# A change to a kernel

A Trainium2 kernel in raw Bass. Each change is traced through the code before it is run; then its result is given, and at the end why.

## The inputs

From the reference program:

~~~python
kernel_name = 'mk_flamingo_gated_d2_seqx_r8_1630c6'
~~~

The reference program's inputs, by name, type and shape:

~~~text
x: float32 [32, 64, 512]
ctx_4096: float32 [32, 64, 512]
g_xattn: float32 [2]
g_ffn: float32 [2]
L0_xattn_Wq: float32 [512, 512]
L0_xattn_bq: float32 [512]
L0_xattn_Wk: float32 [512, 128]
L0_xattn_bk: float32 [128]
L0_xattn_Wv: float32 [512, 128]
L0_xattn_bv: float32 [128]
L0_xattn_Wo: float32 [512, 512]
L0_xattn_bo: float32 [512]
L0_ffn_gate_w: float32 [16, 512]
L0_ffn_bias: float32 [16]
L0_ffn_Wg: float32 [16, 256, 512]
L0_ffn_Wu: float32 [16, 256, 512]
L0_ffn_Wd: float32 [16, 512, 256]
L0_ffn_Sg: float32 [256, 512]
L0_ffn_Su: float32 [256, 512]
L0_ffn_Sd: float32 [512, 256]
L1_xattn_conv_w: float32 [1, 2, 7]
L1_xattn_bn_gamma: float32 [1]
L1_xattn_bn_beta: float32 [1]
L1_ffn_Wb: float32 [512, 512]
L1_ffn_bias: float32 [512]
L1_ffn_Wr: float32 [8, 512]
L1_ffn_A: float32 [8, 16, 512]
L1_ffn_Bm: float32 [8, 512, 16]
~~~

## The kernel

This version passes the check below. Parts that the changes do not touch are left out, as marked.

~~~python
from contextlib import ExitStack
import concourse.bass as bass
from concourse import mybir
F32 = mybir.dt.float32
F32R = mybir.dt.float32r
I32 = mybir.dt.int32
ALU = mybir.AluOpType
ACT = mybir.ActivationFunctionType
AX = mybir.AxisListType.X
P = 128
B, S, D = 32, 64, 512
T = B * S
NT = T // P
KD = D // P
NKV, NG, HD = 8, 4, 16
E, I, TOPK = 16, 256, 4
WGU = KD * 2 * I
WALL = WGU + (I // P) * D
NU = T * TOPK // P + E
NSEL = 38
NSUB = S - NSEL
# ... lines 22 to 25 left out
BIG = 3.0e38
C_GATE, C_RB, C_CONV, C_BN, C_BQ, C_BK, C_BV = 0, 4, 20, 34, 36, 40, 41
C_ALL = 42
def holds(n, least):
    return n >= least if isinstance(n, int) else True
def below(n, limit):
    return n < limit if isinstance(n, int) else True
def block_program(nc, io, stop):
    (x_in, ctxT_in, cst_in, wq_in, wkv_in, wo_in, bo_in, gate_in, wall_in,
     wb_in, aw_in, bm_in, b1_in, out) = io
    with ExitStack() as ctx:
        def sb(name, shape, dt=F32, stack=ctx):
            return stack.enter_context(nc.sbuf_tensor(name, shape, dt))
        def sem(name):
            return ctx.enter_context(nc.semaphore(name))
        bank = [ctx.enter_context(nc.psum_tensor(f"bank{i}", [P, 512], F32)) for i in range(8)]
        X = sb("X", [P, NT, D])
        ctxT = sb("ctxT", [P, KD, T])
        cst = sb("cst", [P, C_ALL])
        tg = sb("tg", [P, 4])
        eps = sb("eps", [P, 1])
        ident = sb("ident", [P, P])
        stats = sb("stats", [P, NT, 6])
        mu = sb("mu", [P, NT])
        va = sb("va", [P, NT])
        dm = sb("dm", [P, NT])
        sd = sb("sd", [P, NT])
        rs = sb("rs", [P, NT])
        nb = sb("nb", [P, NT])
        xn = [sb(f"xn{j}", [P, D]) for j in range(2)]
        neg = sb("neg", [P, 8, S])
        best = sb("best", [P, 8, 8])
        band = sb("band", [P, 2, 384])
        with ExitStack() as s1:
            sb("wraw_kept", [P, WALL], F32, s1)
# ... lines 61 to 84 stand in the diff
            sc = sb("sc", [P, NT, 24], F32, sr)
            scr = sb("scr", [P, NT, 24], F32, sr)
            v8 = sb("v8", [P, NT, 8], F32, sr)
            wsum = sb("wsum", [P, NT], F32, sr)
# ... lines 89 to 95 stand in the diff
            ucnt = sb("ucnt", [P, E], I32, sr)
            ushf = sb("ushf", [P, E], I32, sr)
            unum = sb("unum", [P, E], F32, sr)
            uend = sb("uend", [P, E], F32, sr)
            ubase = sb("ubase", [P, E], F32, sr)
            ones16 = sb("ones16", [P, E], F32, sr)
            uiota = sb("uiota", [1, NU], F32, sr)
            ueid = sb("ueid", [1, NU + 1], F32, sr)
            lower = sb("lower", [P, P], F32, sr)
            onesm = sb("onesm", [P, P], F32, sr)
        with ExitStack() as s2:
            wraw = sb("wraw", [P, 2, WALL], F32, s2)
            wh = sb("wh", [P, 3, WALL], F32R, s2)
            wl = sb("wl", [P, 3, WALL], F32R, s2)
            gw = sb("gw", [P, KD, E], F32, s2)
            gwh = sb("gwh", [P, KD, E], F32R, s2)
            gwl = sb("gwl", [P, KD, E], F32R, s2)
            xh = [sb(f"xh{j}", [P, KD, P], F32R, s2) for j in range(2)]
            xl = [sb(f"xl{j}", [P, KD, P], F32R, s2) for j in range(2)]
            sg = [sb(f"sg{j}", [P, I], F32, s2) for j in range(2)]
            zz = [sb(f"zz{j}", [P, I], F32, s2) for j in range(2)]
            zh = [sb(f"zh{j}", [P, 2, P], F32R, s2) for j in range(2)]
            zl = [sb(f"zl{j}", [P, 2, P], F32R, s2) for j in range(2)]
            yo = [sb(f"yo{j}", [P, D], F32, s2) for j in range(2)]
# ... lines 120 to 126 left out
            zero = sb("zero", [P, D], F32, s2)
# ... lines 128 to 133 left out
        with ExitStack() as s3:
# ... lines 135 to 137 left out
            maps = sb("maps", [P, 2, KD, 2, B], F32, s3)
            bsel = sb("bsel", [P, 2], F32, s3)
            tot = sb("tot", [P, KD, B], F32, s3)
            ones3 = sb("ones3", [P, P], F32, s3)
            zc = sb("zc", [P, 2, KD, B], F32, s3)
            zq = sb("zq", [P, 2, KD, B], F32, s3)
# ... lines 144 to 147 left out
            amap = sb("amap", [P, 2, KD, B], F32, s3)
            asel = [sb(f"asel{j}", [P, KD, P], F32, s3) for j in range(2)]
            wb = sb("wb", [P, KD, D], F32, s3)
            aw = sb("aw", [P, KD, 136], F32, s3)
            bm = sb("bm", [P, D], F32, s3)
            b1 = sb("b1", [P, D], F32, s3)
            wbs = [sb(f"wbs{i}", [P, KD, D], F32R, s3) for i in range(2)]
            aws = [sb(f"aws{i}", [P, KD, 136], F32R, s3) for i in range(2)]
            bms = [sb(f"bms{i}", [P, D], F32R, s3) for i in range(2)]
            fh = [sb(f"fh{j}", [P, KD, P], F32R, s3) for j in range(2)]
            fl = [sb(f"fl{j}", [P, KD, P], F32R, s3) for j in range(2)]
            pr = [sb(f"pr{j}", [P, 16], F32, s3) for j in range(2)]
            prr = [sb(f"prr{j}", [P, 16], F32, s3) for j in range(2)]
            m8 = [sb(f"m8{j}", [P, 8], F32, s3) for j in range(2)]
            nm = [sb(f"nm{j}", [P, 8], F32, s3) for j in range(2)]
            lw = [sb(f"lw{j}", [P, LE], F32, s3) for j in range(2)]
            hw = [sb(f"hw{j}", [P, P], F32, s3) for j in range(2)]
            hth = [sb(f"hth{j}", [P, P], F32R, s3) for j in range(2)]
            htl = [sb(f"htl{j}", [P, P], F32R, s3) for j in range(2)]
            fo = [sb(f"fo{j}", [P, D], F32, s3) for j in range(2)]
        xn_d = nc.dram_tensor("xn_d", (T + P, D), F32, kind="Internal").ap()
        acc_d = nc.dram_tensor("acc_d", (T + P, D), F32, kind="Internal").ap()
        tab_d = nc.dram_tensor("tab_d", (NU * P, 2), I32, kind="Internal").ap()
# ... lines 171 to 177 stand in the diff
            rsig rstep rmm tables scat tab0 ids_in pad_in
            g_in0 g_in1 gid aid u_tx u_hi u_lo u_gu u_sg u_z u_zt u_zh u_zl u_y u_yo add_out0 add_out1
            tstep xload nb_ready y3a w4_hi cpre tot_ps tot_sb
            l3 t_done x3_done d3 c3 m3 r3 mstep carried sel_ready utab sum_step bn_step bn_mm bn_act cstep y3p y3 y3t x3_sum
            konst3 w4_split l4 f_tx f_hi f_lo f_h f_base f_step f_exp f_hw f_ht f_hth f_htl f_out f_fin out_d0 out_d1 x4b""".split()
        sm = {n: sem(n) for n in names}
        block = ctx.enter_context(nc.Block())
        def carry(eng):
            eng.sem_inc(sm["carried"], 1)
        def split3(eng, dst, a, b, k_list, first, last):
            n, m = 0, 3 * len(k_list)
            for k in k_list:
                for ia, ib in ((0, 0), (0, 1), (1, 0)):
                    ins = eng.matmul(dst, a[ia](k), b[ib](k), start=(first and n == 0), stop=(last and n == m - 1),
                                     skip_group_check=True)
                    n += 1
            return ins
        @block.sync
        def _(sp):
            sp.dma_start(cst[:], cst_in).then_inc(sm["cst_in"], 16)
            x_v = x_in.rearrange("(t p) d -> p t d", p=P)
            c_v = ctxT_in.rearrange("(k p) n -> p k n", p=P)
            sp.dma_start(wkv[:].rearrange("p k g m -> p k (g m)"), wkv_in.rearrange("(k p) n -> p k n", p=P)).then_inc(sm["wkv_in"], 16)
            sp.dma_start(ctxT[:, :, 0:512], c_v[:, :, 0:512]).then_inc(sm["ctx_in"], 16)
            sp.dma_start(X[:, 0:4, :], x_v[:, 0:4, :]).then_inc(sm["x_in"], 16)
            sp.dma_start(wq[:].rearrange("p k g m -> p k (g m)"), wq_in.rearrange("(k p) n -> p k n", p=P)).then_inc(sm["watt_in"], 16)
# ... lines 204 to 209 left out
            sp.wait_ge(sm["watt_in"], 16)
            sp.dma_start(wo[:], wo_in.rearrange("g p n -> p g n")).then_inc(sm["watt_in"], 16)
            sp.dma_start(bo[:], bo_in).then_inc(sm["watt_in"], 16)
# ... lines 213 to 288 left out
                sp.wait_ge(sm[f"out_d{j}"], 16 * (NT // 2))
        @block.gpsimd
        def _(pool):
            kc = [0]
            def k0(ins):
                kc[0] += 1
                ins.then_inc(sm["konst"], 1)
                pool.wait_ge(sm["konst"], kc[0])
            k0(pool.memset(ident[:], 0.0))
            k0(pool.memset(eps[:], EPS))
            k0(pool.memset(wide[:], 0.0))
            k0(pool.affine_select(wide[:], wide[:], [[-1, 390]], ALU.not_equal, 1.0, base=P + 3, channel_multiplier=1))
            k0(pool.memset(hmask[:], 1.0))
            for j in range(2):
                k0(pool.memset(vblk[j][:], 0.0))
            k0(pool.affine_select(ident[:], ident[:], [[-1, P]], ALU.not_equal, 1.0, base=0, channel_multiplier=1))
            k0(pool.affine_select(hmask[:], hmask[:], [[-HD, NKV]], ALU.is_ge, 0.0, base=0, channel_multiplier=1))
            for j in range(2):
                k0(pool.memset(vblk[j][0:S, :, 32:33], 1.0))
                k0(pool.memset(vblk[j][S:P, :, 33:34], 1.0))
            k0(pool.affine_select(hmask[:], hmask[:], [[HD, NKV]], ALU.is_ge, 0.0, base=HD - 1, channel_multiplier=-1))
# ... lines 310 to 326 stand in the diff
            for b in range(2):
                prepare(b, b)
            add_bias(0)
            with pool.Fori(1, B // 2) as h:
                for j in range(2):
                    prepare(2 * h + j, j)
                add_bias(h)
            if stop == 1:
                return
            pool.wait_ge(sm["x1_done"], NT)
            k0(pool.memset(zero[:], 0.0))
            k0(pool.memset(ids[:], 0))
            k0(pool.iota(ids[:, :, 0], [[0, NU]], base=T, channel_multiplier=1))
            k0(pool.memset(lower[:], 1.0))
            k0(pool.memset(onesm[:], 1.0))
            k0(pool.memset(ones16[:], 1.0))
            k0(pool.iota(tok[:], [[P, NT]], base=0, channel_multiplier=1))
            k0(pool.iota(uiota[:], [[1, NU]], base=0, channel_multiplier=0, allow_small_or_imprecise_dtypes=True))
            k0(pool.memset(sc[:, :, E:24], -BIG))
            k0(pool.affine_select(lower[:], lower[:], [[1, P]], ALU.is_gt, 0.0, base=0, channel_multiplier=-1))
            pool.dma_start(tab_d.rearrange("(p u) o -> p (u o)", p=P), ids[:].rearrange("p u o -> p (u o)"))\
# ... lines 348 to 351 left out
            pool.tensor_tensor(wl[:, 2, :], wraw[:, 0], wh[:, 2, :].bitcast(F32), ALU.subtract).then_inc(sm["s_split"], 1)
# ... lines 353 to 363 left out
            def gather(n, j):
# ... lines 365 to 371 left out
                carry(pool)
                pool.indirect_dma_start(xn[j][:], None, xn_d, bass.IndirectOffsetOnAxis(ap=gidx[j][:, 0:1], axis=0))\
                    .then_inc(sm[f"g_in{j}"], 16)
            def add_results(n, j):
# ... lines 376 to 382 left out
                carry(pool)
# ... lines 384 to 400 left out
            def k3(ins, wait=True):
                kd[0] += 1
                ins.then_inc(sm["konst3"], 1)
# ... lines 404 to 406 left out
            k3(pool.affine_select(bsel[:], bsel[:], [[-S, 2]], ALU.is_ge, 0.0, base=0, channel_multiplier=1))
            k3(pool.affine_select(bsel[:], bsel[:], [[S, 2]], ALU.is_ge, 0.0, base=S - 1, channel_multiplier=-1))
            k3(pool.memset(pr[0][:], -1.0))
            k3(pool.memset(pr[1][:], -1.0))
            def rest(t, j):
# ... lines 412 to 414 left out
                pool.tensor_tensor(sf[j][:], x3T[:, :, bass.ds(t * P, P)], cf[j][:], ALU.subtract).then_inc(sm["d3"], 1)
# ... lines 416 to 420 left out
            for n, (raw, parts) in enumerate(((wb, wbs), (aw, aws), (bm, bms))):
                pool.wait_ge(sm["w4_hi"], n + 1)
                pool.tensor_tensor(parts[1][:], raw[:], parts[0][:].bitcast(F32), ALU.subtract).then_inc(sm["w4_split"], 1)
            k3(pool.tensor_scalar(b1[:], b1[:], tg[:, 3:4], None, ALU.mult))
            def blend(h):
                t = 2 * h
                mk = ctxT[:, :, bass.ds(t * P, P)].rearrange("p k (b c) -> p k b c", c=S)
                av = asel[0][:].rearrange("p k (b c) -> p k b c", c=S)
                if holds(t, 2):
                    pool.wait_ge(sm["y3"], t - 1)
                pool.tensor_tensor(av, mk, amap[:, 1, :, bass.ds(2 * t, 2)].unsqueeze(3).broadcast_to([P, KD, 2, S]),
                                   ALU.mult).then_inc(sm["y3p"], 1)
                pool.wait_ge(sm["y3p"], t + 1)
                pool.tensor_tensor(av, av, amap[:, 0, :, bass.ds(2 * t, 2)].unsqueeze(3).broadcast_to([P, KD, 2, S]),
# ... lines 435 to 441 left out
            def add_bias4(t):
                pool.wait_ge(sm["l4"], t + 1)
                pool.tensor_tensor(X[:, bass.ds(t, 1), :], X[:, bass.ds(t, 1), :], b1[:].unsqueeze(1), ALU.add)\
# ... lines 445 to 448 left out
        def _(act):
# ... lines 450 to 456 left out
            def proj_out(s, r):
                act.wait_ge(sm["proj_done"], 6 * s + r + 1)
                cols = bass.ds(s * 512, 512)
                dst, at, scale = ((KT[:, cols], C_BK, 1.0), (VT[:, cols], C_BV, 1.0))[r] if r < 2 else \
                    (QT[:, r - 2, cols], C_BQ + r - 2, 0.25)
                act.activation(dst, bank[r % 2][:], ACT.Identity, bias=cst[:, at:at + 1], scale=scale)\
                    .then_inc(sm["proj_out"], 1)
            def stage1a(s):
# ... lines 465 to 470 left out
                for i in range(4):
# ... lines 472 to 475 left out
                    act.copy(xnT[:, :, i * P:(i + 1) * P],
# ... lines 477 to 481 left out
                stage1a(s)
            def exps(u, j):
                act.wait_ge(sm["dif_ready"], u + 1)
                if holds(u, 2):
                    act.wait_ge(sm["pt_done"], u - 1)
                act.activation(prob[j][:], dif[j][:].rearrange("p h k -> p (h k)"), ACT.Exp).then_inc(sm["exp_done"], 1)
            def prob_out(u, j):
                act.wait_ge(sm["pt_done"], u + 1)
                if holds(u, 2):
                    act.wait_ge(sm["pv_done"], u - 1)
                act.copy(probT[j][:].rearrange("p a q -> p (a q)"), bank[2 + j][:]).then_inc(sm["ptc_done"], 1)
            def v_out(b, j):
                act.wait_ge(sm["v_done"], b + 1)
                if holds(b, 2):
                    act.wait_ge(sm["pv_done"], 2 * b - 2)
                v = bank[5][:, 0:P].rearrange("p (a h d) -> p a h d", a=4, h=2)
                act.copy(vblk[j][0:S, :, 0:HD], v[0:S, :, 0, :]).then_inc(sm["v_ready"], 1)
                act.copy(vblk[j][S:P, :, HD:2 * HD], v[S:P, :, 1, :]).then_inc(sm["v_ready"], 1)
            def yT_out(u, i):
                act.wait_ge(sm["yt_done"], u + 1)
# ... lines 502 to 508 stand in the diff
                if below(u, 2 * B - 1):
                    exps(u + 1, (i + 1) % 2)
                if below(u, 2 * B):
                    prob_out(u, i % 2)
                if i % 2 == 1 and below(u, 2 * B - 1):
                    v_out((u + 1) // 2, (i + 1) // 2 % 2)
                if holds(u, 2) and below(u, 2 * B + 2):
                    yT_out(u - 2, (i - 2) % 4)
            v_out(0, 0)
            exps(0, 0)
            for i in range(4):
                att_act(i, i)
            with act.Fori(1, NT - 1) as t:
                for i in range(4):
                    att_act(4 * t + i, i)
            for u in range(2 * B - 4, 2 * B + 2):
                att_act(u, u % 4)
            if stop == 1:
                return
            def hi(p, n, j):
# ... lines 529 to 531 left out
                act.copy(xh[j][:].rearrange("p k n -> p (k n)"), bank[j][:]).then_inc(sm[p + "hi"], 1)
# ... lines 533 to 537 left out
            def z_hi(p, n, j):
# ... lines 539 to 541 left out
                act.copy(zh[j][:].rearrange("p k n -> p (k n)"), bank[4][:, 0:I]).then_inc(sm[p + "zh"], 1)
            def logits_out(n, j):
# ... lines 544 to 546 left out
                act.copy(lgT[j][:], bank[4 + j][0:E, 0:P]).then_inc(sm["a_rtc"], 1)
# ... lines 548 to 556 left out
            act.copy(wh[:, 2, :], wraw[:, 0]).then_inc(sm["s_hi"], 1)
# ... lines 558 to 561 left out
            def r_hi(n, j):
# ... lines 563 to 565 left out
                act.copy(xh[j][:].rearrange("p k n -> p (k n)"), bank[j][:]).then_inc(sm["r_hi"], 1)
# ... lines 567 to 577 left out
            def hi_parts(f):
                act.wait_ge(sm["wraw_in"], 16 * f + 32)
                for half in range(2):
                    cols = slice(half * WALL // 2, (half + 1) * WALL // 2)
                    act.copy(wh[:, bass.ds(f % 3, 1), cols].rearrange("p a n -> p (a n)"),
# ... lines 583 to 636 left out
            def x3_out(t, j):
                act.wait_ge(sm["t_done"], t + 1)
                act.copy(x3T[:, :, bass.ds(t * P, P)], bank[j][:].rearrange("p (k n) -> p k n", k=KD))\
                    .then_inc(sm["x3_done"], 1)
                act.wait_ge(sm["tot_ps"], t + 1)
                act.copy(tot[:, :, bass.ds(2 * t, 2)], bank[6 + j][:, 0:8].rearrange("p (k b) -> p k b", k=KD))\
# ... lines 643 to 657 left out
            for raw, parts in ((wb, wbs), (aw, aws), (bm, bms)):
                act.copy(parts[0][:], raw[:]).then_inc(sm["w4_hi"], 1)
# ... lines 660 to 663 left out
            def blend_odd(h):
# ... lines 665 to 667 left out
                for k in range(KD):
                    for b in range(2):
                        ins = act.activation(asel[1][:, k, b * S:(b + 1) * S],
                                             ctxT[:, k, bass.ds(t * P + b * S, S)], ACT.Identity,
                                             bias=amap[:, 0, k, bass.ds(2 * t + b, 1)],
                                             scale=amap[:, 1, k, bass.ds(2 * t + b, 1)])
                ins.then_inc(sm["y3a"], 1)
# ... lines 675 to 681 left out
            def f_hi(n, j):
# ... lines 683 to 685 left out
                act.copy(fh[j][:].rearrange("p k n -> p (k n)"), bank[j][:]).then_inc(sm["f_hi"], 1)
# ... lines 687 to 690 left out
            def f_hth(n, j):
# ... lines 692 to 694 left out
                act.copy(hth[j][:], bank[6][:, 0:P]).then_inc(sm["f_hth"], 1)
# ... lines 696 to 711 left out
        def _(dve):
# ... lines 713 to 715 left out
            def ln_scale(lo, n, tiles, count):
# ... lines 717 to 719 left out
                for n_, ins in enumerate((
                        lambda: dve.tensor_tensor(mu[:, at], m_e, m_o, ALU.add),
                        lambda: dve.tensor_scalar(mu[:, at], mu[:, at], 0.5, None, ALU.mult),
                        lambda: dve.tensor_tensor(dm[:, at], m_e, m_o, ALU.subtract),
                        lambda: dve.tensor_tensor(dm[:, at], dm[:, at], dm[:, at], ALU.mult),
                        lambda: dve.tensor_tensor(va[:, at], v_e, v_o, ALU.add),
                        lambda: dve.tensor_scalar(va[:, at], va[:, at], 1.0 / D, None, ALU.mult),
                        lambda: dve.scalar_tensor_tensor(va[:, at], dm[:, at], 0.25, va[:, at], ALU.mult, ALU.add))):
                    ins().then_inc(sm["lnvar"], 1)
# ... lines 729 to 732 left out
            def ln_apply(t, j, done):
                return dve.tensor_scalar(xn[j][:], X[:, bass.ds(t, 1), :].rearrange("p a d -> p (a d)"),
                                         mu[:, bass.ds(t, 1)],
                                         rs[:, bass.ds(t, 1)], ALU.subtract, ALU.mult).then_inc(sm[done], 1)
            cc = [0]
            def c(ins):
                cc[0] += 1
                ins.then_inc(sm["cstep"], 1)
# ... lines 741 to 751 left out
            dve.tensor_scalar(cst[:, C_BQ:C_BQ + NG], cst[:, C_BQ:C_BQ + NG], 0.25, None, ALU.mult).then_inc(sm["sum_step"], 1)
# ... lines 753 to 762 left out
            def choose(g, k, blk, rnd):
# ... lines 764 to 766 left out
                src = src.rearrange("p (b c) -> p b c", c=S)
                if rnd == 0:
# ... lines 769 to 772 left out
                    carry(dve)
                for b in range(8):
                    ins = dve.max(best[:, b, :], neg[:, b, :])
                ins.then_inc(sm["tstep"], 1)
                dve.wait_ge(sm["tstep"], c0 + 1)
                if rnd < 3:
                    carry(dve)
                if rnd == 3:
# ... lines 781 to 783 left out
                    carry(dve)
                for b in range(8):
                    ins = dve.match_replace(neg[:, b, :], best[:, b, :], neg[:, b, :], -BIG)
                ins.then_inc(sm["tstep"], 1)
                dve.wait_ge(sm["tstep"], c0 + 2)
                if rnd < 3:
                    carry(dve)
# ... lines 791 to 793 left out
            with dve.Fori(1, 4) as s:
                stage1a(s)
                dve.wait_ge(sm["proj_done"], 6 * s)
                for rnd in range(4):
                    choose(s - 1, 0, s - 1, rnd)
            def shift(u, j):
                dve.wait_ge(sm["s_ready"], u + 1)
                sc_v = bank[j][:].rearrange("p (h k) -> p h k", h=NKV)
                dve.tensor_reduce(mx[j][:], sc_v, AX, ALU.max).then_inc(sm["mx_ready"], 1)
                dve.wait_ge(sm["mx_ready"], u + 1)
                if holds(u, 2):
                    dve.wait_ge(sm["exp_done"], u - 1)
                dve.tensor_tensor(dif[j][:], sc_v, mx[j][:].unsqueeze(2).broadcast_to([P, NKV, S]), ALU.subtract)\
                    .then_inc(sm["dif_ready"], 1)
            def normalise(u, j):
                dve.wait_ge(sm["pv_done"], u + 1)
                o = bank[6][:, 0:136].rearrange("p (a n) -> p a n", a=4)
                dve.reciprocal(rec[j][:], o[:, :, 32:34]).then_inc(sm["rec_ready"], 1)
                dve.wait_ge(sm["rec_ready"], u + 1)
                if holds(u, 2):
                    dve.wait_ge(sm["yt_done"], u - 1)
# ... lines 815 to 820 stand in the diff
                dve.scalar_tensor_tensor(X[:, bass.ds(t, 1), :].rearrange("p a d -> p (a d)"), bank[4][:], tg[:, 0:1],
                                         X[:, bass.ds(t, 1), :].rearrange("p a d -> p (a d)"), ALU.mult, ALU.add)\
                    .then_inc(sm["x1_done"], 1)
                dve.wait_ge(sm["x1_done"], t + 1)
                ln_stats(t)
            def att_dve(u, i):
                if below(u, 2 * B - 1):
# ... lines 828 to 833 stand in the diff
            shift(0, 0)
            for i in range(4):
                att_dve(i, i)
            with dve.Fori(1, NT - 1) as t:
                for i in range(4):
# ... lines 839 to 847 stand in the diff
                return
            dve.wait_ge(sm["x1_done"], NT)
            ln_scale(0, NT, 2 * NT, 5)
            for n, (o, i) in enumerate(((gwh, gw), (gwl, gw))):
                dve.wait_ge(sm["gw_in"], 16)
                if n == 0:
                    dve.tensor_copy(gwh[:], gw[:]).then_inc(sm["sum_step"], 1)
                    dve.wait_ge(sm["sum_step"], 2)
                else:
                    dve.tensor_tensor(gwl[:], gw[:], gwh[:].bitcast(F32), ALU.subtract).then_inc(sm["sum_step"], 1)
            def x2n(n, j):
                if holds(n, 2):
                    dve.wait_ge(sm["r_tx"], n - 1)
                    dve.wait_ge(sm[f"store_in{j}"], 16 * (n // 2))
                ln_apply(n, j, "n2")
            def lo(p, n, j):
                dve.wait_ge(sm[p + "hi"], n + 1)
                dve.tensor_tensor(xl[j][:].rearrange("p k n -> p (k n)"), bank[j][:],
                                  xh[j][:].rearrange("p k n -> p (k n)").bitcast(F32), ALU.subtract)\
                    .then_inc(sm[p + "lo"], 1)
            def z_lo(p, n, j):
                dve.wait_ge(sm[p + "zh"], n + 1)
                dve.tensor_tensor(zl[j][:].rearrange("p k n -> p (k n)"), bank[4][:, 0:I],
                                  zh[j][:].rearrange("p k n -> p (k n)").bitcast(F32), ALU.subtract)\
# ... lines 872 to 886 left out
            def r_lo(n, j):
                dve.wait_ge(sm["r_hi"], n + 1)
                dve.tensor_tensor(xl[j][:].rearrange("p k n -> p (k n)"), bank[j][:],
                                  xh[j][:].rearrange("p k n -> p (k n)").bitcast(F32), ALU.subtract)\
# ... lines 891 to 899 left out
            for n in range(NT - 2, NT):
                route_dve(n, n % 2)
            rc = [0]
            def r(ins, wait=True):
                rc[0] += 1
                ins.then_inc(sm["rstep"], 1)
                if wait:
                    dve.wait_ge(sm["rstep"], rc[0])
            dve.wait_ge(sm["rsig"], 1)
            dve.wait_ge(sm["konst"], KONST2)
            rb = cst[:, C_RB:C_RB + E].unsqueeze(1).broadcast_to([P, NT, E])
            r(dve.tensor_tensor(sc[:, :, 0:E], sc[:, :, 0:E], rb, ALU.add))
            for t in range(NT):
                r(dve.max(v8[:, t, :], sc[:, t, 0:E]), t == NT - 1)
            r(dve.tensor_reduce(wsum[:], v8[:, :, 0:TOPK], AX, ALU.add))
            r(dve.tensor_scalar(wsum[:], wsum[:], 1e-20, None, ALU.add))
            r(dve.reciprocal(wrec[:], wsum[:]))
            r(dve.tensor_scalar(wrec[:], wrec[:], tg[:, 2:3], None, ALU.mult))
            r(dve.memset(v8[:, :, TOPK:8], -BIG))
            for t in range(NT):
                r(dve.match_replace(scr[:, t, :], v8[:, t, :], sc[:, t, :], BIG), t == NT - 1)
# ... lines 921 to 935 stand in the diff
            r(dve.tensor_tensor_scan(uend[:], ones16[:], unum[:], 0.0, ALU.mult, ALU.add))
            r(dve.tensor_tensor(ubase[:], uend[:], unum[:], ALU.subtract))
            r(dve.tensor_scalar(ubase[:], ubase[:], float(P), 1.0, ALU.mult, ALU.add))
            r(dve.tensor_tensor(slot[:], bank[7][:, 0:NT * E].rearrange("p (t e) -> p t e", e=E),
                                pre[:, :, 0:NT].rearrange("p e t -> p t e"), ALU.add))
            r(dve.tensor_tensor(slot[:], slot[:], ubase[:].unsqueeze(1).broadcast_to([P, NT, E]), ALU.add))
            r(dve.tensor_tensor(slot[:], slot[:], sel[:], ALU.mult))
            for t in range(NT):
                r(dve.max(k8[:, t, :], slot[:, t, :]), t == NT - 1)
            r(dve.tensor_scalar(sidx[:], k8[:, :, 0:TOPK], -1.0, None, ALU.add))
            for k in range(TOPK):
                r(dve.tensor_tensor(eq[:], slot[:], k8[:, :, k:k + 1].broadcast_to([P, NT, E]), ALU.is_equal))
                r(dve.tensor_tensor(eq[:], eq[:], sc[:, :, 0:E], ALU.mult))
                r(dve.tensor_reduce(wk[:, :, k], eq[:], AX, ALU.add))
            r(dve.tensor_tensor(wk[:], wk[:], wrec[:].unsqueeze(2).broadcast_to([P, NT, TOPK]), ALU.mult))
            r(dve.tensor_scalar(tix[:], sidx[:], P - 1, None, ALU.bitwise_and))
            r(dve.tensor_scalar(tiy[:], sidx[:], 7, None, ALU.arith_shift_right))
            r(dve.scalar_tensor_tensor(tix[:], tix[:], float(NU), tiy[:], ALU.mult, ALU.add))
            r(dve.tensor_copy(tw[:, :, :, 0], tok[:].unsqueeze(2).broadcast_to([P, NT, TOPK])))
            r(dve.tensor_copy(tw[:, :, :, 1].bitcast(F32), wk[:]))
            dve.sem_inc(sm["tables"], 1)
            def lo_parts(f):
                for half in range(2):
# ... lines 959 to 961 left out
                    ins = dve.tensor_tensor(wl[:, three, cols].rearrange("p a n -> p (a n)"),
                                            wraw[:, two, cols].rearrange("p a n -> p (a n)"),
                                            wh[:, three, cols].rearrange("p a n -> p (a n)").bitcast(F32), ALU.subtract)
                ins.then_inc(sm["w_split"], 1)
            def unit_tables():
                r(dve.tensor_tensor(ule[:], uend[0:1, :].unsqueeze(1).broadcast_to([1, NU, E]),
                                    uiota[:].unsqueeze(2).broadcast_to([1, NU, E]), ALU.is_le))
# ... lines 969 to 1039 left out
            def features_rest(t, j):
                dve.wait_ge(sm["d3"], t + 1)
                dve.tensor_reduce(maps[:, 0, :, 1, bass.ds(2 * t, 2)], sf[j][:].rearrange("p k (b c) -> p k b c", c=S),
                                  AX, ALU.max).then_inc(sm["m3"], 1)
            def features(t, j):
# ... lines 1045 to 1051 left out
                cv = cf[j][:].rearrange("p k (b c) -> p k b c", c=S)
# ... lines 1053 to 1068 left out
            c(dve.tensor_tensor(maps[:, 1, :, 1, :], tot[:], maps[:, 1, :, 0, :], ALU.subtract))
# ... lines 1070 to 1072 left out
            def b_(ins):
                bc[0] += 1
                ins.then_inc(sm["bn_step"], 1)
                dve.wait_ge(sm["bn_step"], bc[0])
            dve.wait_ge(sm["bn_mm"], 1)
            b_(dve.tensor_copy(zc[:], bank[4][:, 0:2 * KD * B].rearrange("p (k r b) -> p r k b", k=KD, r=2)))
            b_(dve.tensor_reduce(part[:], zc[:].rearrange("p r k b -> p r (k b)"), AX, ALU.add))
            dve.wait_ge(sm["bn_mm"], 2)
            b_(dve.tensor_scalar(mean[:], bank[5][:, 0:2], 1.0 / (B * D), None, ALU.mult))
            for rr in range(2):
                b_(dve.tensor_scalar(zc[:, rr], zc[:, rr], mean[:, rr:rr + 1], None, ALU.subtract))
# ... lines 1084 to 1086 left out
            b_(dve.tensor_scalar(var[:], bank[5][:, 0:2], 1.0 / (B * D), None, ALU.mult))
# ... lines 1088 to 1094 left out
            b_(dve.tensor_tensor(amap[:, 1], amap[:, 1], amap[:, 0], ALU.subtract))
# ... lines 1096 to 1128 left out
            def f_lo(n, j):
                dve.wait_ge(sm["f_hi"], n + 1)
                dve.tensor_tensor(fl[j][:].rearrange("p k n -> p (k n)"), bank[j][:],
                                  fh[j][:].rearrange("p k n -> p (k n)").bitcast(F32), ALU.subtract)\
                    .then_inc(sm["f_lo"], 1)
            def f_route(n, j):
                dve.wait_ge(sm["f_h"], n + 1)
                carry(dve)
                hb = bank[4 + j]
                step = [0]
                def q(ins):
                    step[0] += 1
                    ins.then_inc(sm["f_step"], 1)
                    dve.wait_ge(sm["f_step"], NF * n + step[0])
                    if step[0] in (4, 8):
                        carry(dve)
# ... lines 1145 to 1159 left out
                dve.tensor_tensor(hw[j][:].rearrange("p (e r) -> p e r", e=LE), hb[:, 0:P].rearrange("p (e r) -> p e r", e=LE),
                                  lw[j][:].unsqueeze(2).broadcast_to([P, LE, LR]), ALU.mult).then_inc(sm["f_hw"], 1)
            def f_htl(n, j):
                dve.wait_ge(sm["f_hth"], n + 1)
                dve.tensor_tensor(htl[j][:], bank[6][:, 0:P], hth[j][:].bitcast(F32), ALU.subtract).then_inc(sm["f_htl"], 1)
# ... lines 1165 to 1194 left out
        def _(pe):
            pe.wait_ge(sm["konst"], KONST1)
            def turn(dst, src, wait_sem, count):
                for k in range(KD):
                    ins = pe.transpose(dst[:, k * P:(k + 1) * P], src[:, k * P:(k + 1) * P], ident[:])
                ins.then_inc(sm[wait_sem], 1)
            def proj(s, r):
                if r >= 2 or holds(s, 1):
                    pe.wait_ge(sm["proj_out"], 6 * s + r - 1)
                for k in range(KD):
                    w = wkv[:, k, r, :] if r < 2 else wq[:, k, r - 2, :]
                    x = ctxT[:, k, bass.ds(s * 512, 512)] if r < 2 else xnT[:, k, :]
                    ins = pe.matmul(bank[r % 2][:], w, x, start=(k == 0), stop=(k == KD - 1))
                ins.then_inc(sm["proj_done"], 1)
            def stage1a(s):
                pe.wait_ge(sm["ctx_in"], 16 * s + 16)
                for r in range(2):
                    proj(s, r)
                for i in range(4):
                    t = 4 * s + i
                    pe.wait_ge(sm["xn_ready"], t + 1)
                    if holds(t, 2):
                        pe.wait_ge(sm["xnT_ready"], t - 1)
                    turn(bank[2 + i % 2], xn[i % 2], "tx_done", t)
                pe.wait_ge(sm["xnT_ready"], 4 * s + 4)
                if not holds(s, 1):
                    pe.wait_ge(sm["watt_in"], 16)
                for r in range(2, 6):
                    proj(s, r)
            pe.wait_ge(sm["wkv_in"], 16)
            stage1a(0)
# ... lines 1226 to 1240 stand in the diff
                    pe.wait_ge(sm["ptc_done"], u - 1)
                turn(bank[2 + j], prob[j], "pt_done", u)
# ... lines 1243 to 1249 stand in the diff
                pe.wait_ge(sm["ptc_done"], u + 1)
                pe.wait_ge(sm["v_ready"], 2 * (u // 2) + 2)
                if holds(u, 1):
                    pe.wait_ge(sm["yn_ready"], u)
                for a in range(4):
                    ins = pe.matmul(bank[6][:, 34 * a:34 * a + 34], probT[j][:, a, :],
                                    vblk[i // 2 % 2][:, a, :], start=True, stop=True)
                ins.then_inc(sm["pv_done"], 1)
# ... lines 1258 to 1273 stand in the diff
                if i == 2 and holds(u, 4):
                    project(t - 1)
                if i % 2 == 1 and below(u, 2 * B - 1):
                    values((u + 1) // 2, (i + 1) // 2 % 2)
                if holds(u, 1) and below(u, 2 * B + 1):
                    weigh(u - 1, (i - 1) % 4)
                if holds(u, 2) and below(u, 2 * B + 2):
                    y_turn(u - 2, i % 2)
                if below(u, 2 * B - 2):
                    scores(u + 2, (i + 2) % 4)
            scores(0, 0)
            scores(1, 1)
            values(0, 0)
            for i in range(4):
                att_pe(i, i, 0)
            with pe.Fori(1, NT - 1) as t:
                for i in range(4):
                    att_pe(4 * t + i, i, t)
            for u in range(2 * B - 4, 2 * B + 2):
                att_pe(u, u % 4, u // 4)
            project(NT - 1)
# ... lines 1295 to 1298 left out
            def gate_up(p, n, j, at):
# ... lines 1300 to 1302 left out
                w = [(lambda k, m=m: m[:, at, k * D:(k + 1) * D]) for m in (wh, wl)]
                split3(pe, bank[2 + j][:], parts(xh[j], xl[j]), w, range(KD), True, True).then_inc(sm[p + "gu"], 1)
            def z_turn(p, n, j):
# ... lines 1306 to 1308 left out
                for k in range(2):
                    ins = pe.transpose(bank[4][:, k * P:(k + 1) * P], zz[j][:, k * P:(k + 1) * P], ident[:])
                ins.then_inc(sm[p + "zt"], 1)
            def down(p, n, j, at, freed):
# ... lines 1313 to 1315 left out
                w = [(lambda k, m=m: m[:, at, WGU + k * D:WGU + (k + 1) * D]) for m in (wh, wl)]
                split3(pe, bank[5 + j][:], parts(zh[j], zl[j]), w, (0, 1), True, True).then_inc(sm[p + "y"], 1)
            def logits(n, j):
# ... lines 1319 to 1321 left out
                split3(pe, bank[4 + j][0:E, 0:P], parts(gwh, gwl), parts(xh[j], xl[j]), range(KD), True, True)\
# ... lines 1323 to 1409 left out
            def x3_turn(t, j):
# ... lines 1411 to 1415 left out
                for k in range(KD):
                    ins = pe.matmul(bank[6 + j][:, 2 * k:2 * k + 2], xn[j][:, k * P:(k + 1) * P], bsel[:], start=True, stop=True)
                ins.then_inc(sm["tot_ps"], 1)
# ... lines 1419 to 1426 left out
            for ko in range(KD):
                terms = [(ch, ki) for ki in range(max(0, ko - 1), min(KD, ko + 2)) for ch in range(2)]
                for n, (ch, ki) in enumerate(terms):
                    off = P + P * (ko - ki)
                    ins = pe.matmul(bank[4][:, ko * 64:(ko + 1) * 64], band[:, ch, off:off + P],
                                    maps[:, ch, ki].rearrange("p r b -> p (r b)"),
                                    start=(n == 0), stop=(n == len(terms) - 1))
            ins.then_inc(sm["bn_mm"], 1)
# ... lines 1435 to 1455 left out
            def f_low(n, j):
# ... lines 1457 to 1459 left out
                split3(pe, bank[4 + j][:, 0:136], parts(fh[j], fl[j]), parts(*aws), range(KD), True, True)\
# ... lines 1461 to 1466 left out
            def f_base(n, j):
                if holds(n, 2):
                    pe.wait_ge(sm["f_out"], n - 1)
                split3(pe, bank[2 + j][:], parts(fh[j], fl[j]), parts(*wbs), range(KD), True, False)\
                    .then_inc(sm["f_base"], 1)
            def f_up(n, j):
                pe.wait_ge(sm["f_htl"], n + 1)
                split3(pe, bank[2 + j][:], (lambda k: hth[j][:], lambda k: htl[j][:]),
# ... lines 1475 to 1495 left out
def kernel(**inputs):
# ... lines 1497 to 1502 left out
    head = a["L0_xattn_bq"].reshape(NKV, NG, HD).transpose(0, 2, 1).reshape(P, NG)
    cols = [head, a["L0_xattn_bk"][:, None], a["L0_xattn_bv"][:, None]]
    cst = np.concatenate([np.broadcast_to(np.concatenate(rows), (P, C_BQ))] + cols, axis=1)
# ... lines 1506 to 1511 left out
    arrays = {
        "x": a["x"].reshape(T, D),
        "ctxT": a["ctx_4096"].reshape(T, D).T,
        "cst": cst,
        "wq": a["L0_xattn_Wq"].reshape(D, NKV, NG, HD).transpose(0, 2, 1, 3).reshape(D, D),
        "wkv": np.concatenate([a["L0_xattn_Wk"], a["L0_xattn_Wv"]], axis=1),
        "wo": a["L0_xattn_Wo"].reshape(NKV, NG, HD, D).transpose(1, 0, 2, 3).reshape(NG, P, D),
        "bo": np.broadcast_to(a["L0_xattn_bo"], (P, D)),
# ... lines 1520 to 1522 left out
        "aw": np.concatenate([a["L1_ffn_A"].reshape(LE * LR, D), a["L1_ffn_Wr"]]).T,
        "bm": a["L1_ffn_Bm"].transpose(0, 2, 1).reshape(LE * LR, D),
        "b1": np.broadcast_to(a["L1_ffn_bias"], (P, D)),
# ... lines 1526 to 1529 left out
    io.append(nc.dram_tensor("out_0", (T, D), F32, kind="ExternalOutput").ap())
    block_program(nc, io, STOP)
    r = run_bass_kernel_spmd(nc, [arrays], core_ids=[0])
    return r.results[0]["out_0"].reshape(B, S, D)
~~~

## The check

Each version is built for the chip and then run in the instruction-level simulator with its race detector on. The run must end, and the outputs must be finite and agree with the reference within bounds. A version can fail by a data race, a semaphore race, a deadlock, NaN or inf, wrong values, a read of memory that it has not written, or a refusal by the build. The simulator fills memory that was never written with NaN and refuses most reads of bytes that still belong to an earlier tile.

## Change 1, to the kernel above

~~~diff
--- before.py
+++ after.py
@@ -61,24 +61,33 @@
             QT = sb("QT", [P, NG, T], F32, s1)
             KT = sb("KT", [P, T], F32, s1)
             VT = sb("VT", [P, T], F32, s1)
-            xnT = sb("xnT", [P, KD, 512], F32, s1)
-            wq = sb("wq", [P, KD, NG, P], F32, s1)
-            wkv = sb("wkv", [P, KD, 2, P], F32, s1)
             wo = sb("wo", [P, NG, D], F32, s1)
+            woh = sb("woh", [P, NG, D], F32R, s1)
+            wol = sb("wol", [P, NG, D], F32R, s1)
             bo = sb("bo", [P, D], F32, s1)
             hmask = sb("hmask", [P, NKV], F32, s1)
             wide = sb("wide", [P, 390], F32, s1)
-            qTb = [sb(f"qTb{j}", [P, NG, S], F32, s1) for j in range(2)]
-            kblk = [sb(f"kblk{j}", [P, NKV, S], F32, s1) for j in range(2)]
+            kh = sb("kh", [P, S], F32R, s1)
+            kl = sb("kl", [P, S], F32R, s1)
+            qbh = [sb(f"qbh{j}", [P, NG, S], F32R, s1) for j in range(2)]
+            qbl = [sb(f"qbl{j}", [P, NG, S], F32R, s1) for j in range(2)]
+            kbl = [sb(f"kbl{j}", [P, NKV, S], F32R, s1) for j in range(2)]
             vTb = [sb(f"vTb{j}", [P, 2, S], F32, s1) for j in range(2)]
             vblk = [sb(f"vblk{j}", [P, 4, 34], F32, s1) for j in range(2)]
             mx = [sb(f"mx{j}", [P, NKV], F32, s1) for j in range(2)]
-            dif = [sb(f"dif{j}", [P, NKV, S], F32, s1) for j in range(2)]
-            prob = [sb(f"prob{j}", [P, NKV * S], F32, s1) for j in range(2)]
-            probT = [sb(f"probT{j}", [P, 4, P], F32, s1) for j in range(2)]
             rec = [sb(f"rec{j}", [P, 4, 2], F32, s1) for j in range(2)]
             yn = [sb(f"yn{j}", [P, 4, 2, HD], F32, s1) for j in range(2)]
-            yT = sb("yT", [P, NG, P], F32, s1)
+            with ExitStack() as s1a:
+                xnT = sb("xnT", [P, KD, 512], F32, s1a)
+                wq = sb("wq", [P, KD, NG, P], F32, s1a)
+                wkv = sb("wkv", [P, KD, 2, P], F32, s1a)
+            with ExitStack() as s1b:
+                kbh = [sb(f"kbh{j}", [P, NKV, S], F32R, s1b) for j in range(2)]
+                dif = [sb(f"dif{j}", [P, NKV, S], F32, s1b) for j in range(2)]
+                prob = [sb(f"prob{j}", [P, NKV * S], F32, s1b) for j in range(2)]
+                probT = [sb(f"probT{j}", [P, 4, P], F32, s1b) for j in range(2)]
+                yTh = sb("yTh", [P, NG, P], F32R, s1b)
+                yTl = sb("yTl", [P, NG, P], F32R, s1b)
         with ExitStack() as sr:
             sb("wraw_kept2", [P, WALL], F32, sr)
             lgT = [sb(f"lgT{j}", [E, P], F32, sr) for j in range(2)]
@@ -89,7 +98,6 @@
             wrec = sb("wrec", [P, NT], F32, sr)
             sel = sb("sel", [P, NT, E], F32, sr)
             pre = sb("pre", [P, E, NT + 1], F32, sr)
-            scan = sb("scan", [P, E * NT], F32, sr)
             slot = sb("slot", [P, NT, E], F32, sr)
             eq = sb("eq", [P, NT, E], F32, sr)
             k8 = sb("k8", [P, NT, 8], F32, sr)
@@ -171,7 +179,7 @@
         names = """cst_in x_in ctx_in watt_in wkv_in gw_in wraw_in w4_in konst gates
             lnstat lnvar lnsd lnrs
             xn_ready tx_done xnT_ready proj_done proj_out
-            b_ready s_ready mx_ready dif_ready exp_done pt_done ptc_done pv_done rec_ready yn_ready
+            b_ready k_step vt_ready wo_split ytl_done s_ready mx_ready dif_ready exp_done pt_done ptc_done pv_done rec_ready yn_ready
             yt_done ytc_done wo_done x1_done v_done v_ready
             s_hi s_split w_split w_hi n2 store_in0 store_in1 load_in0 load_in1 acc_out0 acc_out1 r_tx r_hi r_lo
             a_tx a_hi a_lo a_rt a_rtc lg_t a_gu a_sg a_z a_zt a_zh a_zl a_y a_x
@@ -310,17 +318,29 @@
             pool.wait_ge(sm["gates"], 1)
             pool.wait_ge(sm["watt_in"], 48)
             k0(pool.tensor_scalar(bo[:], bo[:], tg[:, 0:1], None, ALU.mult))
+            pool.tensor_copy(woh[:], wo[:]).then_inc(sm["wo_split"], 1)
+            pool.wait_ge(sm["wo_split"], 1)
+            pool.tensor_tensor(wol[:], wo[:], woh[:].bitcast(F32), ALU.subtract).then_inc(sm["wo_split"], 1)
             pool.wait_ge(sm["proj_out"], 24)
             def prepare(b, j):
                 if holds(b, 2):
                     pool.wait_ge(sm["s_ready"], 2 * b - 2)
                     pool.wait_ge(sm["v_done"], b - 1)
-                pool.tensor_copy(qTb[j][:], QT[:, :, bass.ds(b * S, S)]).then_inc(sm["b_ready"], 1)
-                kv = KT[:, bass.ds(b * S, S)].unsqueeze(1).broadcast_to([P, NKV, S])
-                pool.tensor_tensor(kblk[j][:], kv, hmask[:].unsqueeze(2).broadcast_to([P, NKV, S]),
+                k, q = KT[:, bass.ds(b * S, S)], QT[:, :, bass.ds(b * S, S)]
+                mask = hmask[:].unsqueeze(2).broadcast_to([P, NKV, S])
+                pool.tensor_copy(kh[:], k).then_inc(sm["k_step"], 1)
+                pool.tensor_copy(qbh[j][:], q).then_inc(sm["b_ready"], 1)
+                pool.wait_ge(sm["k_step"], 2 * b + 1)
+                pool.tensor_tensor(kl[:], k, kh[:].bitcast(F32), ALU.subtract).then_inc(sm["k_step"], 1)
+                pool.tensor_tensor(kbh[j][:], kh[:].bitcast(F32).unsqueeze(1).broadcast_to([P, NKV, S]), mask,
+                                   ALU.mult).then_inc(sm["b_ready"], 1)
+                pool.wait_ge(sm["b_ready"], 4 * b + 1)
+                pool.tensor_tensor(qbl[j][:], q, qbh[j][:].bitcast(F32), ALU.subtract).then_inc(sm["b_ready"], 1)
+                pool.wait_ge(sm["k_step"], 2 * b + 2)
+                pool.tensor_tensor(kbl[j][:], kl[:].bitcast(F32).unsqueeze(1).broadcast_to([P, NKV, S]), mask,
                                    ALU.mult).then_inc(sm["b_ready"], 1)
                 pool.tensor_copy(vTb[j][:], VT[:, bass.ds(b * S, S)].unsqueeze(1).broadcast_to([P, 2, S]))\
-                    .then_inc(sm["b_ready"], 1)
+                    .then_inc(sm["vt_ready"], 1)
             def add_bias(t):
                 pool.tensor_tensor(X[:, bass.ds(t, 1), :], X[:, bass.ds(t, 1), :], bo[:].unsqueeze(1), ALU.add)\
                     .then_inc(sm["x4b"], 1)
@@ -502,7 +522,7 @@
                 if i == 0 and holds(u, 4):
                     act.wait_ge(sm["wo_done"], u // 4)
                 g, b = 2 * (i % 2), i // 2
-                act.copy(yT[:, g:g + 2, b * S:(b + 1) * S],
+                act.copy(yTh[:, g:g + 2, b * S:(b + 1) * S],
                          bank[7][:, 0:P].rearrange("p (g q) -> p g q", g=2))\
                     .then_inc(sm["ytc_done"], 1)
             def att_act(u, i):
@@ -815,6 +835,12 @@
                 dve.tensor_tensor(yn[j][:], o[:, :, 0:32].rearrange("p a (h d) -> p a h d", h=2),
                                   rec[j][:].unsqueeze(3).broadcast_to([P, 4, 2, HD]), ALU.mult)\
                     .then_inc(sm["yn_ready"], 1)
+            def yT_low(u, i):
+                dve.wait_ge(sm["ytc_done"], u + 1)
+                g, b = 2 * (i % 2), i // 2
+                dve.tensor_tensor(yTl[:, g:g + 2, b * S:(b + 1) * S], bank[7][:, 0:P].rearrange("p (g q) -> p g q", g=2),
+                                  yTh[:, g:g + 2, b * S:(b + 1) * S].bitcast(F32), ALU.subtract)\
+                    .then_inc(sm["ytl_done"], 1)
             def residual1(t):
                 dve.wait_ge(sm["wo_done"], t + 1)
                 dve.wait_ge(sm["x4b"], t + 1)
@@ -828,6 +854,8 @@
                     shift(u + 1, (i + 1) % 2)
                 if holds(u, 1) and below(u, 2 * B + 1):
                     normalise(u - 1, (i - 1) % 2)
+                if holds(u, 2) and below(u, 2 * B + 2):
+                    yT_low(u - 2, (i - 2) % 4)
                 if i == 2 and holds(u, 4):
                     residual1((u - 2) // 4 - 1)
             dve.wait_ge(sm["gates"], 1)
@@ -839,9 +867,10 @@
                     if below(t, NT):
                         shift(4 * t + i + 1, (i + 1) % 2)
                         normalise(4 * t + i - 1, (i - 1) % 2)
+                        yT_low(4 * t + i - 2, (i - 2) % 4)
                         if i == 2:
                             residual1(t - 1)
-            for u in range(2 * B - 4, 2 * B + 1):
+            for u in range(2 * B - 4, 2 * B + 2):
                 att_dve(u, u % 4)
             residual1(NT - 1)
             if stop == 1:
@@ -921,15 +950,16 @@
             r(dve.tensor_scalar(sel[:], scr[:, :, 0:E], 1e38, None, ALU.is_gt), False)
             dve.wait_ge(sm["rstep"], rc[0])
             dve.sem_inc(sm["sel_ready"], 1)
+            scan = scr[:].rearrange("p t e -> p (t e)")[:, 0:E * NT]
             r(dve.memset(eq[:], 1.0))
             r(dve.memset(eq[:].rearrange("p t e -> p (t e)")[:, ::NT], 0.0))
             r(dve.memset(pre[:, :, 0], 0.0))
             dve.wait_ge(sm["rmm"], 1)
             r(dve.tensor_copy(slot[:].rearrange("p t e -> p (t e)").rearrange("p (e t) -> p e t", t=NT),
                               bank[7][:, NT * E:2 * NT * E].rearrange("p (t e) -> p e t", e=E)))
-            r(dve.tensor_tensor_scan(scan[:], eq[:].rearrange("p t e -> p (t e)"), slot[:].rearrange("p t e -> p (t e)"),
+            r(dve.tensor_tensor_scan(scan, eq[:].rearrange("p t e -> p (t e)"), slot[:].rearrange("p t e -> p (t e)"),
                                      0.0, ALU.mult, ALU.add))
-            r(dve.tensor_copy(pre[:, :, 1:NT + 1], scan[:].rearrange("p (e t) -> p e t", t=NT)))
+            r(dve.tensor_copy(pre[:, :, 1:NT + 1], scan.rearrange("p (e t) -> p e t", t=NT)))
             r(dve.tensor_scalar(ucnt[:], pre[:, :, NT], float(P - 1), None, ALU.add))
             r(dve.tensor_scalar(ushf[:], ucnt[:], 7, None, ALU.arith_shift_right))
             r(dve.tensor_scalar(unum[:], ushf[:], 1.0, None, ALU.max))
@@ -1226,15 +1256,16 @@
             with pe.Fori(1, 4) as s:
                 stage1a(s)
             pe.wait_ge(sm["proj_out"], 24)
-            pe.wait_ge(sm["watt_in"], 48)
+            pe.wait_ge(sm["wo_split"], 2)
             def scores(u, i):
                 j = i % 2
-                pe.wait_ge(sm["b_ready"], 3 * (u // 2) + 3)
+                pe.wait_ge(sm["b_ready"], 4 * (u // 2) + 4)
                 if holds(u, 2):
                     pe.wait_ge(sm["dif_ready"], u - 1)
                 g, jb = 2 * (i % 2), i // 2 % 2
-                pe.matmul(bank[j][:], qTb[jb][:, g:g + 2, :].rearrange("p g q -> p (g q)"),
-                          kblk[jb][:].rearrange("p h k -> p (h k)"), start=True, stop=True).then_inc(sm["s_ready"], 1)
+                q = [(lambda k, m=m: m[jb][:, g:g + 2, :].rearrange("p g q -> p (g q)")) for m in (qbh, qbl)]
+                kb = [(lambda k, m=m: m[jb][:].rearrange("p h k -> p (h k)")) for m in (kbh, kbl)]
+                split3(pe, bank[j][:], q, kb, (0,), True, True).then_inc(sm["s_ready"], 1)
             def prob_turn(u, j):
                 pe.wait_ge(sm["exp_done"], u + 1)
                 if holds(u, 2):
@@ -1243,7 +1274,7 @@
             def values(b, j):
                 if holds(b, 1):
                     pe.wait_ge(sm["v_ready"], 2 * b)
-                pe.wait_ge(sm["b_ready"], 3 * b + 3)
+                pe.wait_ge(sm["vt_ready"], b + 1)
                 pe.transpose(bank[5][:, 0:P], vTb[j][:].rearrange("p a k -> p (a k)"), ident[:]).then_inc(sm["v_done"], 1)
             def weigh(u, i):
                 j = i % 2
@@ -1258,16 +1289,16 @@
             def y_turn(u, j):
                 pe.wait_ge(sm["yn_ready"], u + 1)
                 if holds(u, 1):
-                    pe.wait_ge(sm["ytc_done"], u)
+                    pe.wait_ge(sm["ytl_done"], u)
                 pe.transpose(bank[7][:, 0:P], yn[j][:].rearrange("p a h d -> p (a h d)"), ident[:])\
                     .then_inc(sm["yt_done"], 1)
             def project(t):
-                pe.wait_ge(sm["ytc_done"], 4 * t + 4)
+                pe.wait_ge(sm["ytl_done"], 4 * t + 4)
                 if holds(t, 1):
                     pe.wait_ge(sm["x1_done"], t)
-                for g in range(NG):
-                    ins = pe.matmul(bank[4][:], yT[:, g, :], wo[:, g, :], start=(g == 0), stop=(g == NG - 1))
-                ins.then_inc(sm["wo_done"], 1)
+                y = [(lambda g, m=m: m[:, g, :]) for m in (yTh, yTl)]
+                w = [(lambda g, m=m: m[:, g, :]) for m in (woh, wol)]
+                split3(pe, bank[4][:], y, w, range(NG), True, True).then_inc(sm["wo_done"], 1)
             def att_pe(u, i, t):
                 if below(u, 2 * B):
                     prob_turn(u, i % 2)
~~~

### Trace

**1. Hunks in order.**
- s1 layout: `xnT`, `wq`, `wkv` move to `s1a`; `kbh`, `dif`, `prob`, `probT`, `yTh`, `yTl` in `s1b` take the same bytes. New: `woh/wol`, `kh/kl`, `qbh/qbl`, `kbl`.
- sr: `scan` removed, later sr buffers move down 1024 B.
- Names: `k_step`, `vt_ready`, `wo_split`, `ytl_done`.
- gpsimd: split of `wo`; `prepare` makes four operands with 4 `b_ready` increments, and `vTb` on `vt_ready`.
- act: `yT_out` writes `yTh`.
- dve: `yT_low` from bank 7; last loop runs to `2 * B + 2`; `scan` becomes a view of `scr`.
- pe: `scores` and `project` use `split3` (banks 0/1 and 4); waits renumbered.

**2. Space.** The base buffers through `band` total about 76540 B. The s1 body: `wraw_kept` 12288, `QT` 32768, `KT`+`VT` 16384, `wo/woh/wol` 24576, `bo` 2048, `hmask`+`wide` 1592, `kh`+`kl` 512, `qbh`+`qbl` 4096, `kbl` 4096, `vTb` 1024, `vblk` 1088, `mx`+`rec` 128, `yn` 1024: 101624 B. s1a is 8192+8192+4096 = 20480; s1b is 4×4096+2×2048 = 20480. Peak with s1 open about 198644 B. The Trainium skill's SBUF page gives about 208 KiB usable. There is room.

**3. Is s1a dead when s1b is first written?** `kbh[0]` is first written in `prepare(0, 0)`, after `pool.wait_ge(sm["proj_out"], 24)`. Six projections in each of four trips give 24; each `proj_out` follows `act.wait_ge(sm["proj_done"], ...)`, so PE has finished reading `wkv`, `wq` and `xnT`. `dif` follows `s_ready`, which follows `b_ready`; `prob`, `probT`, `yTh` and `yTl` hang further down that chain. The overlap is ordered.

**4. Do later stages still land on dead bytes?** In s2, `gw` starts at offset 98304. It used to fall on `kblk[1]`; now it falls on the last 64 bytes of `kbl[1]` and on `vTb`. The gate of its load is in lines left out. `kblk[1]` was read by scores(63), and in att_pe(61) `values(31)` comes before `scores(63)`, so a gate that covered the old reader covers the new ones. `yTh`/`yTl` reach offset 122112, over the tail of s2, where `zero` lies; its memset follows `pool.wait_ge(sm["x1_done"], NT)`, which follows the last `project`. The tail's other buffers are not printed.

**5. Removal of `scan`.** sr ended at about 24772 and ends now at 23748, inside `wraw`'s second slot. `onesm` moves wholly into that slot, but `uend` and `ueid`, read later, were there already. `scr` is 16×24 = 384 elements; the view takes 256. The last reader of `scr` is the `is_gt` into `sel`, followed by `dve.wait_ge(sm["rstep"], rc[0])`, before the scan writes. The number of `r` calls is unchanged.

**6. Split of `wo`.** The pool has waited on `watt_in` 48, so wq, wo and bo landed. `woh` increments to 1, the wait on 1 follows, `wol` increments to 2, and PE waits on 2. These do not use `k0`, so KONST1 and KONST2 keep their values. All operands are in SBUF, legal for GpSimd.

**7. `prepare` counts.** b=0: `kh` makes k_step 1, `qbh` makes b_ready 1; wait k_step 1; `kl` makes k_step 2, `kbh` makes b_ready 2; wait b_ready 1 for `qbl` (3); wait k_step 2 for `kbl` (4). b=31: starts at k_step 62 and b_ready 124, waits 63, 125, 64, ends at 128. `scores(63)` waits 4·31+4 = 128; `values(31)` waits vt_ready 32. Can the `4 * b + 1` wait be met by `kbh` ahead of `qbh`? Both are pool work, and each Q7 core is strict FIFO by the Trainium skill's TensorE page, so all cores finish `qbh` before `kbh` can be done.

**8. Single `kh` and `kl`.** Reads after writes are covered by the two k_step waits. `kl` of b+1 follows a wait on `kh` of b+1, queued behind `kbl` of b. The thin place is `kh` of b+1 overwriting what `kbh` of b reads: no wait stands on that `kbh`. Both instructions are on one engine and touch the same partitions, so the same core reads, then later writes. The GPSIMD page's warning concerns partitions written by a different core, which does not occur. Ordered by the per-core FIFO; how the detector counts it is a residual doubt.

**9. Reuse of the doubled operands.** `prepare(b)` waits s_ready 2b−2, that is units to 2b−3, the last of block b−2, the previous user of slot j. The increment sits on the third matmul of `split3`, and matmuls complete in order. `vTb` is kept by `v_done` b−1.

**10. `split3` use.** For scores m = 3, start at n=0, stop at n=2, products hh, hl, lh into a 512-column bank. For project m = 12. Lambdas bind `m=m` and run at once, so `g` and `jb` are right. Stationary widths are 128. `kbh` is `kh` times 0 or 1, so it keeps the rounded value. The dropped low-low term is small.

**11. Bank 7 and `yT_low`.** PE transposes; act copies and raises `ytc_done`; DVE waits u+1 and reads bank 7 with one PSUM input; PE's next `y_turn` waits `ytl_done` u. No two engines meet in the bank. `yTl` reuse: act waits `wo_done` u//4 before `yTh` of i=0, and DVE follows `ytc_done`.

**12. Deadlock?** Take u=4t+2. PE `project(t-1)` needs ytl_done 4t, from yT_low(4t−1) in DVE's trip 4t+1, which needs y_turn(4t−1) of PE trip 4t+1 and act's copy in the same trip. All precede. DVE in trip 4t+2 does shift(4t+3), normalise(4t+1), yT_low(4t): act's copy of unit 4t waits wo_done t, raised by that `project(t-1)`, issued earlier in PE's trip; then `residual1(t-1)` needs the same value. First trips: u=2 and 3 serve units 0 and 1; the loop at t=1 starts with unit 2. Last: range(60, 66) gives yT_low(63) at u=65, ytl_done 64, met by `project(15)`. No cycle.

**13. Weighing.** No fault was found on the printed lines. The riskiest new access is `kh` overwritten at b+1 behind the unawaited `kbh`, closed by same-core FIFO order; the riskiest overlap is s1b over s1a, closed by `pool.wait_ge(sm["proj_out"], 24)`. The unseen `gw` gate and rounding by `pool.tensor_copy` into F32R remain small doubts. The forecast is a pass; a data race would be the next candidate.

Verdict before the run: it passes the check (chance of passing: 77 in 100).

### Result

The version failed with a data race.

~~~text
RaceCondition: Single-core race (core 0)
WRITE(kh) without proper synchronization with prior op READ(kh) which is Pool instruction #26, but this WRITE is only synchronized with Pool instructions through #25.
Prior Instruction I-311 :  PL TensorTensor out=[dt.float32r@kbh0_set:[[512, 128], [1, 512]]] in=[dt.float32@kh_set:[[64, 128], [0, 8], [1, 64]], dt.float32@hmask_set:[[8, 128], [1, 8], [0, 64]]] op=AluOpType.mult  update:S[b_ready]++1
Current Instruction I-317 :  PL TensorCopy out=[dt.float32r@kh_set:[[64, 128], [1, 64]]] in=[dt.float32@KT_set+64:[[2048, 128], [1, 64]]]  update:S[k_step]++1
~~~

## Trying a fix

Step 8 named this access: `kh` of block 1 (I-317) overwrites what I-311, Pool #26 and the writer of `kbh0`, reads. The `k_step` wait reaches only #25, `kl`, so same-core order did not suffice; a completion wait is needed. `kl` over unawaited `kbl` is the same slip.

~~~diff
--- before.py
+++ after.py
@@ -327,4 +327,6 @@
                     pool.wait_ge(sm["s_ready"], 2 * b - 2)
                     pool.wait_ge(sm["v_done"], b - 1)
+                if holds(b, 1):
+                    pool.wait_ge(sm["b_ready"], 4 * b)
                 k, q = KT[:, bass.ds(b * S, S)], QT[:, :, bass.ds(b * S, S)]
                 mask = hmask[:].unsqueeze(2).broadcast_to([P, NKV, S])
~~~

Before block b, exactly 4b increments of `b_ready` have been issued, so the wait covers the last readers of both `kh` and `kl` from block b-1. They need nothing from later Pool work, so no cycle arises, and no count or byte changes. Remaining risks are the left-out load gates over the new layout, the `b_ready` wait at 4b+1, and a later race that the early stop hid. A pass is more likely than not. Chance of passing: 77 in 100.

The patched version passed the check.

The run confirms that the check accepts `b_ready` at `4 * b` before `kh` is rewritten; the patched version was not run on a chip. The patch cures the fault for the check and keeps the whole change, but `kh` of the next block can no longer overlap `qbl` and `kbl` of the last one. "`kl` over unawaited `kbl` is the same slip" is false: `kl` already followed a `k_step` wait on the new `kh`, queued behind `kbl`. No other place needs mending.

## Why change 1 failed

The message shows the rule: on Pool, the detector wants a write after a read covered by a semaphore wait or an explicit drain, and queue order alone does not count.

Before the change no shared buffer stood between blocks: `kblk` and `qTb` were doubled, and the `s_ready` wait guarded their rewrite. At 2b−2 that wait reaches only block b−2, too early for a single `kh`.

A chip is likely unharmed (not run). All operands start at partition 0, so each Q7 core reads and later rewrites its own partitions, and the Trainium skill's TensorE page calls GPSIMD strict FIFO per Q7. The wait satisfies the checker rather than curing chip damage.

On a chip. Only the checker objects to this; by the code and the pages no harm to the result on a chip follows (not run).

The trace in hindsight. Step 8 reached the exact pair and wrote "no wait stands on that `kbh`". It then closed the point with "Ordered by the per-core FIFO", leaving the detector as "a residual doubt". The FIFO argument holds for the chip, but the check includes a race detector, and that detector was assumed to accept Pool queue order for a write after a read.

The printed code pointed the other way. `k0` waits on its own increment after every Pool instruction passed to it, and the change itself waits on `k_step` and `b_ready` between its own Pool instructions. Counting what those waits reach shows that they stop one instruction short of `kbh`.

Step 13 named this access as riskiest, yet counted it closed.

To carry over. When a change adds a single staging buffer rewritten each trip on Pool, check that a semaphore wait or an explicit drain before the rewrite covers its last reader from the previous trip, for a wait by counting that reader or a Pool compute instruction queued behind it; this detector does not accept Pool queue order in its place.
